# A change to a kernel

A Trainium2 kernel in Tile. Each change is traced through the code before it is run; then its result is given, and at the end why.

## The inputs

From the reference program:

~~~python
kernel_name = 'mk_sandwich_d2_jaxref_r8_4a3301'
~~~

The reference program's inputs, by name, type and shape:

~~~text
L0_attn_x: float32 [2, 1024, 128]
L0_attn_Wq: float32 [512, 128]
L0_attn_Wk: float32 [512, 128]
L0_attn_Wv: float32 [1024, 128]
L0_ffn_gate_w: float32 [8, 128]
L0_ffn_w1: float32 [8, 128, 128]
L0_ffn_b1: float32 [8, 128]
L0_ffn_w2: float32 [8, 128, 128]
L0_ffn_b2: float32 [8, 128]
L0_ffn_w3: float32 [8, 128, 128]
L0_ffn_b3: float32 [8, 128]
L0_ffn_sw1: float32 [256, 128]
L0_ffn_sw2: float32 [256, 128]
L0_ffn_sw3: float32 [128, 256]
L1_attn_Wq: float32 [128, 128]
L1_attn_bq: float32 [128]
L1_attn_Wk: float32 [128, 128]
L1_attn_bk: float32 [128]
L1_attn_Wv: float32 [128, 128]
L1_attn_bv: float32 [128]
L1_attn_Wo: float32 [128, 128]
L1_attn_bo: float32 [128]
L1_ffn_wqkv: float32 [2, 128, 1536]
L1_ffn_q_scale: float32 [2, 64]
L1_ffn_k_scale: float32 [2, 64]
L1_ffn_wo: float32 [2, 512, 128]
L1_ffn_ln_g: float32 [2, 128]
L1_ffn_ln_b: float32 [2, 128]
L1_ffn_w1: float32 [2, 128, 682]
L1_ffn_b1: float32 [2, 682]
L1_ffn_w2: float32 [2, 341, 128]
L1_ffn_b2: float32 [2, 128]
~~~

## The kernel

This version passes the check below. Parts that the changes do not touch are left out, as marked.

~~~python
from contextlib import ExitStack
from itertools import chain
import numpy as np
import concourse.bass as bass
import concourse.tile as tile
from concourse import mybir
from concourse._compat import with_exitstack
F32 = mybir.dt.float32
F32R = mybir.dt.float32r
F16 = mybir.dt.float16
BF16 = mybir.dt.bfloat16
I32 = mybir.dt.int32
AF = mybir.ActivationFunctionType
ALU = mybir.AluOpType
AX = mybir.AxisListType
PSUM = bass.MemoryType.PSUM
ENGINES = [getattr(mybir.EngineType, n) for n in ("PE", "DVE", "Activation", "Pool")]
B, N, D = 2, 1024, 128
NT = N // 128
# ... lines 20 to 23 left out
class Core:
    def __init__(self, tc, A):
        self.tc, self.nc, self.A = tc, tc.nc, A
        self.last = {}
        self.side = []
    def pool(self, name, bufs, side, **kw):
        return self.tc.tile_pool(name=name, bufs=bufs, side=side, reuse_waits="tile", **kw)
    def psum(self, name, bufs):
        return self.tc.tile_pool(name=name, bufs=bufs, space=PSUM, reuse_waits="tile")
    def f(self, ap):
        return ap.bitcast(F32)
    def mm3(self, out, lh, ll, rh, rl, start=True, stop=True, **kw):
        mm = self.nc.tensor.matmul
        mm(out, lh, rh, start=start, stop=False, **kw)
        mm(out, lh, rl, start=False, stop=False, **kw)
        mm(out, ll, rh, start=False, stop=stop, **kw)
# ... lines 40 to 47 left out
        for _ in range(3):
# ... lines 49 to 52 left out
    def exp_tables(self, after=None):
# ... lines 54 to 57 left out
    def ln_stats(self, pool, src, T=NT, newton=False):
        nc = self.nc
        st = pool.tile([128, T, 6], F32, name="ln_st")
# ... lines 61 to 84 left out
    def ln_to(self, pool, dst, src, mv, rstd, scalar=False):
        if scalar:
            T = len(dst)
# ... lines 88 to 124 left out
    def ln_steps(self, pool, dst, src, per=2):
        nc, T = self.nc, len(dst)
        st = pool.tile([128, T, 6], F32, name="ln_st")
# ... lines 128 to 146 left out
    def add_ln_steps(self, pool, X, src, T, t0, per=2):
# ... lines 148 to 150 left out
    def transposed_steps(self, ps_pool, xn, c, hi, lo, copy=None):
        s = slice(512 * c, 512 * c + 512)
        ps = self.transposed(ps_pool, xn, c)
# ... lines 154 to 160 left out
    def add_ln(self, pool, X, src, T=NT, t0=0, y=None, scalar=False):
# ... lines 162 to 171 left out
        ps = ps_pool.tile([128, 512], F32, name="sm")
# ... lines 173 to 183 left out
def phase1(k, X):
    nc, A = k.nc, k.A
    H, R = 8, 64
    QSCALE = 16.0
    MSCALE = 64.0
    with ExitStack() as es:
        pool = lambda name, bufs: es.enter_context(k.pool(name, bufs, "left"))
        wp = pool("p1w", 1)
        xp = pool("p1x", 1)
        x2 = pool("p1y", 2)
        qp = pool("p1q", 2)
        pp = pool("p1p", 2)
# ... lines 196 to 208 left out
        V = [[wp.tile([128, NT, 2, D + 1], F16, name=f"V{i}{n}") for n in "hl"] for i in range(2)]
# ... lines 210 to 214 left out
        S = {}
        def tokens(b):
            xn = tp.tile([128, NT, D], F32, name="xn")
            xTh, xTl = x2.tile([128, N], F16, name="xTh"), x2.tile([128, N], F16, name="xTl")
            for c in range(2):
                src = X[:, NT * b + 4 * c : NT * b + 4 * c + 4, :]
                dst = [xn[:, 4 * c + t, :] for t in range(4)]
# ... lines 222 to 226 left out
                hi, _ = k.split_r(xTh[:, s], xTl[:, s], k.transposed(ps_sm, xn, c))
# ... lines 228 to 231 left out
        def project(pair, which):
            b, a = pair // 4, pair % 4
            xTh, xTl = S["x", b]
# ... lines 235 to 240 left out
            hi, lo = qp.tile([128, N], F16, name=n + "h"), qp.tile([128, N], F16, name=n + "l")
            S[n, pair] = hi, lo
            scaled(hi, lo, flat(ps), QSCALE / VSCALE)
        def values_of(pair, c):
            b, a = pair // 4, pair % 4
            xTh, xTl = S["x", b]
# ... lines 247 to 255 left out
        rows = (slice(0, 64), slice(64, 128))
        def maxima(n):
            u, i = n // 8, n % 8
            pair, t, c = u // 2, 4 * (u % 2) + i // 2, i % 2
# ... lines 260 to 280 left out
        def scores(n):
            u, j = n // 8, n % 8
            pair, c = u // 2, u % 2
            (qh, ql), (kh, kl), m = S["q", pair], S["k", pair], S["m", u]
            ks, qs = slice(128 * j, 128 * j + 128), slice(512 * c, 512 * c + 512)
            st = big()
# ... lines 287 to 293 left out
            hl = pp.tile([128, 2, 2, 512], F16, name="hl", bufs=18)
            nc.scalar.copy(hl[:, 0], p)
            S["lo"] = nc.gpsimd.tensor_tensor(hl[:, 1], p, hl[:, 0], ALU.subtract)
            S["p", n] = hl
        def values(n):
            u, i = n // 8, n % 8
            pair, c, e = u // 2, u % 2, i % 2
# ... lines 301 to 304 left out
            for j in range(NT):
                hl = S["p", 8 * u + j]
                k.mm3(po, hl[:, 0, e, ts], hl[:, 1, e, ts], vh[:, j, e, :], vl[:, j, e, :], start=j == 0, stop=j == NT - 1)
        def accumulate(n):
            u, i = n // 8, n % 8
            pair, c, e = u // 2, u % 2, i % 2
            b, h, t = pair // 4, 2 * (pair % 4) + e, 4 * c + i // 2
            po = S.pop(("u", n))
# ... lines 313 to 325 left out
        steps = B * H // 2 * 16
# ... lines 327 to 331 left out
        for _ in tokens(0):
# ... lines 333 to 342 left out
        done = 0
        ahead = 12
        lag = 9
# ... lines 346 to 383 left out
def phase2(k, X):
    nc, A = k.nc, k.A
    E = 8
    with ExitStack() as es:
# ... lines 388 to 394 left out
        work = lambda: gp.tile([128, NT, 128], F32, name="work")
# ... lines 396 to 400 left out
        W = {}
# ... lines 402 to 409 left out
        S = {}
        def tokens(b, xp):
# ... lines 412 to 416 left out
            xTh = xp.tile([128, N], F32R, name="xTh")
            xTl = xp.tile([128, N], F32R, name="xTl")
# ... lines 419 to 427 left out
        def gates(b, xp):
# ... lines 429 to 434 left out
            bc = lambda ap: ap.unsqueeze(2).to_broadcast([128, NT, E])
# ... lines 436 to 447 left out
            other = sc.unsqueeze(2).to_broadcast([128, NT, E, E])
            nc.vector.tensor_tensor(cmp, other, mine, ALU.is_gt)
            nc.vector.tensor_tensor(c2, other, mine, ALU.is_equal)
            yield
            nc.vector.tensor_tensor(c2, c2, k.tri.unsqueeze(1).to_broadcast([128, NT, E, E]), ALU.mult)
            nc.vector.tensor_tensor(cmp, cmp, c2, ALU.add)
            rank = gp.tile([128, NT, E], F32, name="rank")
            nc.vector.tensor_reduce(rank, cmp, AX.X, ALU.add)
            rows = work()
            nc.gpsimd.memset(rows, 0.0)
            for o in (0, 32):
                nc.vector.tensor_scalar(rows[:, :, o : o + E], rank, 1.5, None, ALU.is_lt)
            nc.vector.tensor_tensor(rows[:, :, 64 : 64 + E], sc, rows[:, :, 0:E], ALU.mult)
            yield
            rT = xp.tile([128, N], F32R, name="rT")
            sT = gp.tile([128, N], F32, name="sT")
            for c in range(2):
                s = slice(512 * c, 512 * c + 512)
                ps = k.transposed(ps_sm, rows, c)
                nc.scalar.copy(rT[0:64, s], ps[0:64, :])
                nc.scalar.copy(sT[64 : 64 + E, s], ps[64 : 64 + E, :])
                yield
            sd = dp.tile([E, N], F32, name="sd")
# ... lines 471 to 475 left out
        def biases():
# ... lines 477 to 480 left out
            nc.vector.tensor_tensor(b3r[32:64, :], b3n[32:64, :], k.f(b3r[32:64, :]), ALU.subtract)
            bc = lambda ap, d: ap.unsqueeze(d).to_broadcast([128, E, D])
            nc.vector.tensor_tensor(b3s, bc(k.f(b3r), 1), bc(k.bsel, 2), ALU.mult)
        sw3 = sp.tile([128, 2, D], F32, name="sw3")
        nc.sync.dma_start(sw3, A["t_sw"][:, 4:6, :])
        for n in ("sw", "w1", "w3"):
            yield from load(sp, n, 4 if n == "sw" else E, work(), nc.gpsimd)
# ... lines 488 to 494 left out
        ps_big = es.enter_context(k.psum("p2b", 3))
        xp = pool("p2z", 2)
        vp = pool("p2v", 2)
        op = pool("p2o", 2)
        wp = pool("p2w", 1)
        x1 = pool("p2y", 1)
        w2 = wp.tile([128, E, D], F32, name="w2")
        nc.sync.dma_start(w2, A["t_w2"])
        def outs(b):
            S[b] += (xp.tile([128, N], F32, name="yT"),)
        wl = lambda n, i: (W[n][0][:, i, :], W[n][1][:, i, :])
        def product(ps, w, hi, lo, start=True):
            for c in range(2):
                s = slice(512 * c, 512 * c + 512)
                k.mm3(ps[:, c, :], *w, hi[:, s], lo[:, s], start=start)
        def tile_of(name, dt=F32, **kw):
            return vp.tile([128, N], dt, name=name, **kw)
        def fetch(b, e):
            if e >= 0:
                sb = tile_of("sb")
                S["dma"] = nc.sync.dma_start(sb, S[b][4][e, :].partition_broadcast(128))
                S["s", b, e] = sb
        def stage_a(b, e):
            xT, xTh, xTl = S[b][:3]
            if e < 0:
                S["x", b, e] = xTh, xTl
                return
            xs = tile_of("xs")
            nc.vector.tensor_tensor(xs, xT, S.pop(("s", b, e)), ALU.mult)
            xh, xl = tile_of("xh", F32R, bufs=3), tile_of("xl", F32R, bufs=3)
            nc.scalar.copy(xh, xs)
            S["xl"] = nc.gpsimd.tensor_tensor(xl, xs, k.f(xh), ALU.subtract)
            S["x", b, e] = xh, xl
        def stage_b(b, e):
            xh, xl = S.pop(("x", b, e))
            p1, p3 = big(), big()
            h = tile_of("h", bufs=3)
            x3 = tile_of("x3")
            if e < 0:
                product(p1, wl("sw", e + 2), xh, xl)
                S["silu"] = nc.scalar.activation(x3, flat(p1), AF.Silu)
                product(p3, wl("sw", e + 4), xh, xl)
                nc.vector.tensor_tensor(h, flat(p3), x3, ALU.mult)
            else:
                product(p1, wl("w1", e), xh, xl)
                S["silu"] = silu = nc.scalar.activation(h, flat(p1), AF.Silu, bias=b1(e))
                if (b, e) == units[-1]:
# ... lines 542 to 545 left out
                product(p3, wl("w3", e), xh, xl, start=False)
            if e >= 0:
                nc.scalar.copy(x3, flat(p3))
            S["h", b, e] = h, x3
        def stage_c(b, e):
            h, x3 = S.pop(("h", b, e))
# ... lines 552 to 556 left out
            if e == -2:
                nc.scalar.copy(yT, flat(p2))
                return
            if e < 0:
                nc.vector.tensor_tensor(yT, flat(p2), yT, ALU.add)
                return
            y = op.tile([128, N], F32, name="y")
            S["mult"] = nc.vector.scalar_tensor_tensor(y, flat(p2), b2(e), x3, ALU.add, ALU.mult)
            (nc.gpsimd if e % 2 else nc.vector).tensor_tensor(yT, yT, y, ALU.add)
        def finish(b):
            yT = S[b][5]
            for c in range(2):
# ... lines 569 to 572 left out
                k.add_ln(xp, X, lambda t: ps[:, t, :], 4, NT * b + 4 * c)
        units = [(b, e) for b in range(B) for e in range(-2, E)]
        n = len(units)
        ahead = chain(tokens(1, x1), gates(1, x1))
        for i in range(-2, n + 3):
            if 0 <= i < n:
                if units[i][1] == -2:
                    outs(units[i][0])
                stage_b(*units[i])
            if 0 <= i - 1 < n:
                stage_c(*units[i - 1])
            if i + 2 < n:
                stage_a(*units[i + 2])
            if 0 <= i + 4 < n:
                fetch(*units[i + 4])
            if i == 2:
                for f in k.later:
                    f(xp)
                k.later.clear()
            if i >= 2:
                next(ahead, 0)
                next(ahead, 0)
            for b in range(B):
                if i - 2 == units.index((b, E - 1)):
                    finish(b)
            if i >= 13:
                k.tick(S["silu"], S["dma"], S["xl"], S["mult"])
                k.tick(S["silu"], S["dma"], S["xl"], S["mult"])
def phase3(k, X):
    nc, A = k.nc, k.A
    G, HD = 4, 8
    with ExitStack() as es:
        pool = lambda name, bufs: es.enter_context(k.pool(name, bufs, "left"))
        cp = pool("p3c", 1)
        xp = pool("p3x", 1)
        ps_sm = k.ps_sm
        work = lambda: xp.tile([128, NT, D], F32, name="work")
        causal = cp.tile([128, 2, 128], BF16, name="causal")
# ... lines 611 to 621 stand in the diff
        bvo = cp.tile([128, 2, D], F32, name="bvo")
        for i, n in enumerate(("bv", "bo")):
# ... lines 624 to 633 stand in the diff
            wqk[n] = h, l
            yield
        wvo = {}
        for n in "vo":
            w = work()[:, 0, :]
            nc.sync.dma_start(w, A["L1_attn_W" + n])
            h = cp.tile([128, D], F32R, name=f"w{n}h")
            l = cp.tile([128, D], F32R, name=f"w{n}l")
            k.split_r(h, l, w)
            wvo[n] = h, l
            yield
        S = {}
        def tokens(b):
            Xb = X[:, NT * b : NT * b + NT, :]
            mv, rstd = k.ln_stats(xp, lambda t: Xb[:, t, :])
            yield
            xn = work()
            xTh = xp.tile([128, N], F32R, name="xTh")
            xTl = xp.tile([128, N], F32R, name="xTl")
            S["x", b] = xTh, xTl
            for c in range(2):
                for t in range(4 * c, 4 * c + 4):
                    k.ln_apply(xn[:, t, :], Xb[:, t, :], mv, rstd, t)
                yield
                ps = k.transposed(ps_sm, xn, c)
                s = slice(512 * c, 512 * c + 512)
                k.split_r(xTh[:, s], xTl[:, s], ps)
                yield
        yield from tokens(0)
        yield "main"
        wp = pool("p3w", 1)
        pp = pool("p3p", 4)
# ... lines 666 to 690 stand in the diff
                ps = ps_sm.tile([128, 4, D], F32, name="sm")
                for i in range(4):
                    ts = slice(512 * c + 128 * i, 512 * c + 128 * i + 128)
                    k.mm3(ps[:, i, :], xTh[:, ts], xTl[:, ts], *wvo["v"])
# ... lines 695 to 782 stand in the diff
            c, j = order[n % 12]
# ... lines 784 to 803 stand in the diff
                S["ot", n] = ot
        def outputs(n):
            if ("ot", n) not in S:
                return
            ot = S.pop(("ot", n))
            u, c = n // 12, order[n % 12][0]
# ... lines 810 to 816 stand in the diff
            nc.vector.tensor_tensor(dst, ps[:, :, :, 0:HD], ri.unsqueeze(3).to_broadcast([128, 4, 4, HD]), ALU.mult)
            if g == G - 1:
                ends.append(finish(b, c))
        ends = []
        def finish(b, c):
            yield
            oh = op.tile([128, 512], F32R, name="oh", bufs=1)
# ... lines 824 to 830 stand in the diff
            nc.vector.tensor_tensor(ps, ps, bvo[:, 1, :].unsqueeze(1).to_broadcast([128, 4, D]), ALU.add)
# ... lines 832 to 872 stand in the diff
    WS = 256.0
    with ExitStack() as es:
        pool = lambda name, bufs: es.enter_context(k.pool(name, bufs, "right"))
        cp = pool("p4c", 1)
        ps_sm = k.ps_sm
        mask = cp.tile([128, 2, 128], BF16, name="mask")
        nc.gpsimd.dma_start(mask, A["c_mask"])
        mask0 = cp.tile([128, 2, 128], BF16, name="mask0")
        nc.gpsimd.dma_start(mask0, A["c_mask0"])
        identb = cp.tile([128, 128], BF16, name="identb")
        nc.gpsimd.tensor_copy(identb, k.ident)
        pick = cp.tile([128, H, 128], F16, name="pick")
        nc.sync.dma_start(pick, A["c_pick4"])
        fac = cp.tile([128, NT], F32, name="fac")
        nc.sync.dma_start(fac, A["c_fac"])
        sh = cp.tile([128, 2, 128], F32, name="sh")
        nc.sync.dma_start(sh, A["c_shift"])
        yield
        Z = [cp.tile([128, 4, 256], F16, name=f"Z{i}") for i in range(2)]
        mz = [cp.tile([128, 128], F16, name=f"mz{i}") for i in range(2)]
        mTs = [cp.tile([128, 128], F16, name=f"mT{i}") for i in range(3)]
        for m in mTs:
            nc.sync.dma_start(m, A["c_rows4"][int(m is mTs[2])])
        for i in range(2):
            nc.sync.dma_start(Z[i], A["c_none"])
            nc.sync.dma_start(mz[i], A["c_none"][:, 0, 0:128])
        F = [cp.tile([128, NT, D], F32, name="F0")]
        yield
        def normalize(b):
            x = [X[:, NT * b + t, :] for t in range(NT)]
            yield from k.ln_steps(cp, [F[b][:, t, :] for t in range(NT)], lambda t: x[t])
        W = {}
        def weights(l, own, work):
            def split(name, shape, src):
                w = work(shape)
                nc.sync.dma_start(w, src)
                yield
                nc.gpsimd.tensor_scalar(w, w, WS, None, ALU.mult)
                yield
                h, lo = own.tile(shape, F16, name=name + "h"), own.tile(shape, F16, name=name + "l")
                nc.scalar.copy(h, w)
                yield
                nc.gpsimd.tensor_tensor(lo, w, h, ALU.subtract)
                return h, lo
            wq = yield from split("wq", [128, 1024], A["L1_ffn_wqkv"][l][:, 0:1024])
            qs = own.tile([128, 2, 2, HD], F32, name="qs")
            nc.sync.dma_start(qs, A["t_qks"][l].partition_broadcast(128))
            tab = own.tile([128, 4, NT, HD], F32, name="tab")
# ... lines 921 to 927 left out
            for j in range(4):
                yield
                nc.gpsimd.tensor_tensor(tab[:, j], tab[:, j], qs[:, j // 2, j % 2, :].unsqueeze(1).to_broadcast([128, NT, HD]), ALU.mult)
# ... lines 931 to 934 left out
            nc.gpsimd.tensor_scalar(col[:, 0:3], col[:, 0:3], WS, None, ALU.mult)
            W[l] = *wq, wo, *w1, w2, col, tab, *wv
        S = {}
        xc = [[cp.tile([128, 1], F16, name=f"xc{b}{n}") for n in "hl"] for b in range(B)]
        late_half = slice(64, 128)
        places = [ps_sm]
        def stage_x(l, b, c):
            hTh = cp.tile([128, 512], F16, name="hTh", bufs=2)
            hTl = cp.tile([128, 512], F16, name="hTl", bufs=2)
# ... lines 944 to 946 left out
            for h, x in zip((hTh, hTl), xc[b]):
                nc.scalar.copy(h[late_half, 0:1], x[late_half] if c else k.zero[late_half])
# ... lines 949 to 951 left out
        def work0(shape):
            t = k.acc.rearrange("p t d -> p (t d)")
            n = int(np.prod(shape[1:]))
            return t[:, :n] if len(shape) == 2 else t[:, :n].rearrange("p (a d) -> p a d", d=D)
        yield from normalize(0)
        yield from weights(0, cp, work0)
# ... lines 958 to 961 left out
        wp = pool("p4w", 1)
        F.append(wp.tile([128, NT, D], F32, name="F1"))
        sp = pool("p4s", 2)
        ps = [es.enter_context(k.psum(f"p4{n}", b)) for n, b in zip("xyz", (3, 3, 1))]
        turn = [6]
        def bank(kind=None):
            turn[0] = (turn[0] + 1) % 7
            return ps[turn[0] // 3].tile([128, 512], F32, name="b1")
        class FromBank:
            tile = staticmethod(lambda shape, dt, name: bank())
        def from_bank(shape, dt):
            t = bank()
            if dt == F16:
                t = t.bitcast(F16)
            return t[:, :shape[1]]
        from_sm = lambda shape, dt: ps_sm.tile(shape, dt, name="sm")
# ... lines 978 to 983 left out
        RV = 6
        RK = 5
        K, V, Vs = [None] * RK, [None] * RV, [None] * RV
        for i in reversed(range(RV)):
            if i < RK:
                K[i] = wp.tile([128, H, 192], F16, name=f"K{i}")
            V[i] = wp.tile([128, H, HD + 1], F32, name=f"V{i}")
            Vs[i] = wp.tile([128, H, HD + 1], F32, name=f"Vs{i}")
        xm = [wp.tile([128, 64], F32, name=f"xm{b}") for b in range(B)]
# ... lines 993 to 995 left out
        engine = lambda n, i: ENG[n] if SPAN[0] <= i < SPAN[1] else EDGE.get(n, ENG[n])
        eng = lambda n, i=8: {"a": nc.scalar, "d": nc.vector, "p": nc.gpsimd}[engine(n, i)]
        def cpy(n, dst, src, i=8):
            (nc.scalar.copy if engine(n, i) == "a" else eng(n, i).tensor_copy)(dst, src)
        keep = k.tc.keep_in_program_order
        heads = lambda ap: ap.rearrange("p (h d) -> p h d", d=HD)
        where = lambda i: (i // 16, i // 8 % 2, i % 8)
        pair = lambda ap: ap.rearrange("p (a e) d -> p a (e d)", e=2)
# ... lines 1004 to 1007 left out
        def stage_a(i):
            l, b, t = where(i)
            wqh, wql, tab = W[l][0], W[l][1], W[l][7]
            hTh, hTl = S["h", l, b, t // 4]
            ts = slice(128 * (t % 4), 128 * (t % 4) + 128)
            rot = ep.tile([128, 2, H, HD], F32, name="rot", bufs=3)
            t2 = ep.tile([128, 2, H, HD], F32, name="t2")
            sq = sq_place
            for j in range(2):
                pj = bank("a")
                js = slice(512 * j, 512 * j + 512)
                k.mm3(pj, hTh[:, ts], hTl[:, ts], wqh[:, js], wql[:, js])
                pv = heads(pj)
                nc.scalar.activation(sq[:, j], pv, AF.Square)
                bc = lambda ap, m: ap.unsqueeze(1).to_broadcast([128, H, m])
                nc.vector.tensor_tensor(rot[:, j], pv, bc(tab[:, 2 * j, t, :], HD), ALU.mult)
                halves = lambda ap: ap.rearrange("p h (e d) -> p h e d", e=2)
                sin = tab[:, 2 * j + 1, t, :].rearrange("p (e d) -> p e d", e=2).unsqueeze(1).to_broadcast([128, H, 2, 32])
                nc.vector.tensor_tensor(halves(t2[:, j]), halves(pv)[:, :, ::-1, :], sin, ALU.mult)
            S["a", i] = rot, t2, sq
        def stage_a1(i):
            rot, t2, sq = S.pop(("a", i))
            for j in (1, 0):
                eng("ra" if j else "rb", i).tensor_tensor(rot[:, j], rot[:, j], t2[:, j], ALU.add)
# ... lines 1032 to 1035 left out
        def stage_a2(i):
# ... lines 1037 to 1040 left out
            exp = nc.scalar.activation(y, z, AF.Exp, scale=-0.5)
# ... lines 1042 to 1094 left out
        def stage_c(i):
# ... lines 1096 to 1102 left out
            for a in range(4):
                for w in range(2):
                    for e, pg in enumerate(pgs):
                        r = slice(64 * e, 64 * e + 64)
                        nc.tensor.matmul(
# ... lines 1108 to 1112 left out
                            tile_position=(64 * e, 64 * w),
# ... lines 1114 to 1117 left out
            if t < NT - 1:
                dst = K[(i + 1) % RK][:, :, 0:64]
# ... lines 1120 to 1129 left out
        def stage_d(i):
# ... lines 1131 to 1134 left out
            for g in range(2):
                st = bank("d").rearrange("p (h w n) -> p h w n", h=4, w=2)
# ... lines 1137 to 1146 left out
        def stage_e(i):
# ... lines 1148 to 1150 left out
            for g in range(2):
                po = bank("e")[:, : 4 * (HD + 1)].rearrange("p (h d) -> p h d", d=HD + 1)
                for j in range(4):
                    for w in range(2):
                        nc.tensor.matmul(
# ... lines 1156 to 1160 left out
                            tile_position=(0, 64 * w),
# ... lines 1162 to 1182 left out
        def stage_g(l, b, t0, T, last):
# ... lines 1184 to 1218 left out
            nc.scalar.activation(hg, ps[:, :n], AF.Identity, scale=col[:, 7:8], bias=col[:, 8:9])
            gh = sp.tile([128, 512], F16, name="gh", bufs=1)[:, :n]
            gl = sp.tile([128, 512], F16, name="gl", bufs=1)[:, :n]
            nc.scalar.activation(gh, ps[:, :n], AF.Identity, scale=col[:, 7:8], bias=col[:, 8:9])
            (nc.vector if last else eng("gl")).tensor_tensor(gl, hg, gh, ALU.subtract)
            yield
            ges = []
            for i in range(3):
                pg = bank("g")[:, :n]
                k.mm3(pg, w1h[:, 3 + i, :], w1l[:, 3 + i, :], gh, gl)
                ge = sp.tile([128, 512], F32, name="ge", bufs=3)[:, :n]
                gelu = nc.scalar.activation(ge, pg, AF.Gelu, bias=col[:, 3 + i : 4 + i], scale=1 / WS)
                k.chain("tables", [gelu.ins])
                ges.append(ge)
            k.exp_tables(gelu)
            yield
            for i, u in enumerate(ges):
                pa = bank("g")[:, :n]
                k.mm3(pa, w1h[:, i, :], w1l[:, i, :], gh, gl)
                nc.vector.scalar_tensor_tensor(u, pa, col[:, i : i + 1], u, ALU.add, ALU.mult)
# ... lines 1239 to 1245 left out
            nc.scalar.activation(yT, py, AF.Identity, bias=col[:, 6:7], scale=1 / WS)
# ... lines 1247 to 1250 left out
            nc.vector.tensor_tensor(F[b][:, g, :], x[:, g, :], ps, ALU.add)
            if l == 1:
# ... lines 1253 to 1259 left out
                nc.vector.tensor_tensor(F[b][:, g, :], F[b][:, g, :], X[:, NT * b + t0 : NT * b + t0 + T, :], ALU.add)
                dst = k.out[b].rearrange("(t p) d -> p t d", p=128)[:, g, :]
                nc.sync.dma_start(dst, F[b][:, g, :])
# ... lines 1263 to 1268 left out
        def advance():
            gens[:] = [g for g in gens if k.in_line(next, g, 0) is None]
        def later(steps):
            while True:
                with ExitStack() as after:
                    for ins in (k.last["tables"], S["kl"].ins, S["kd"].ins):
                        after.enter_context(k.tc.issue_after(ins))
                    if next(steps, steps) is steps:
# ... lines 1277 to 1279 left out
        while i < 32 + late[-1] or gens:
            if i == 2:
                gens.append(normalize(1))
            if i == 3:
                own = es.enter_context(k.pool("p4v", 1, "right"))
            if i == 7:
                gens.append(later(weights(1, own, lambda shape: own.tile(shape, F32, name=f"w{shape[1]}"))))
            for step in ("b0", "a2", "b2", "c2", "a", "e1", "d", "x", "a1", "gated", "f", "start", "c", "gated", "e", "b1"):
                if step == "gated":
                    advance()
                elif step == "start":
                    n = i - late[-1]
                    if n in ENDS:
                        l, b, t = where(n)
                        T = n - ([-1] + ENDS)[ENDS.index(n)]
                        gens.append(stage_g(l, b, t - T + 1, T, n >= LAST))
# ... lines 1296 to 1299 left out
                else:
                    j = names.index(step)
# ... lines 1302 to 1305 left out
def tile_kernel(ctx: ExitStack, tc: tile.TileContext, A, out, first=1, last=4):
    nc = tc.nc
    k = Core(tc, A)
    const = ctx.enter_context(tc.tile_pool(name="const", bufs=1))
    X = const.tile([128, B * NT, D], F32, name="X")
    tokens = lambda t: A["L0_attn_x"].rearrange("b (t p) d -> p (b t) d", p=128)[:, t, :]
    for c in range(2):
        t = slice(4 * c, 4 * c + 4)
        nc.sync.dma_start(X[:, t, :], tokens(t))
    k.ident = const.tile([128, 128], F32, name="ident")
    nc.sync.dma_start(k.ident, A["c_ident"])
    k.ident16 = const.tile([128, 128], F16, name="ident16")
    nc.vector.tensor_copy(k.ident16, k.ident)
# ... lines 1319 to 1322 left out
    k.one = const.tile([128, 1], F32, name="one")
# ... lines 1324 to 1327 left out
    k.ps_sm = ctx.enter_context(tc.tile_pool(name="ps_sm", bufs=1, space=PSUM))
    def rest(eng):
        t = slice(NT, B * NT)
        eng.dma_start(X[:, t, :], tokens(t))
        eng.dma_start(k.tri, A["c_tri"])
        eng.dma_start(k.bsel, A["c_bsel"])
# ... lines 1334 to 1339 left out
    gens = [f(k, X) for f in (phase1, phase2, phase3, phase4)[first - 1 : last]]
# ... lines 1341 to 1344 left out
    for i, g in enumerate(gens):
        while not ready[i]:
            prepare(i)
        def tick(*after):
            with ExitStack() as es:
                for ins in after:
                    es.enter_context(tc.issue_after(ins.ins))
                prepare(i + 1)
        k.tick = tick
        for _ in g:
            pass
    if k.later:
        with k.pool("rest", 1, "left") as pool:
            for f in k.later:
                f(pool)
    for b in () if last == 4 else range(B):
        nc.sync.dma_start(out[b].rearrange("(t p) d -> p t d", p=128), X[:, NT * b : NT * b + NT, :])
def consts():
    c = {}
    c["c_ident"] = np.eye(128, dtype=np.float32)
    sel = np.zeros((128, 8, 128), np.float32)
    bsel = np.zeros((128, 8), np.float32)
    for e in range(8):
        sel[[e, 32 + e], e, :] = 1
        bsel[[e, 32 + e], e] = 1
    c["c_sel"], c["c_bsel"] = sel, bsel
    tri = np.tril(np.ones((8, 8), np.float32), -1)
    c["c_tri"] = np.ascontiguousarray(np.broadcast_to(tri, (128, 8, 8)))
# ... lines 1373 to 1379 stand in the diff
            for i in range(3):
                p = np.float16(rest)
# ... lines 1382 to 1397 stand in the diff
    ok = (j >= q % 64) & (j <= q % 64 + 64)
    ok0 = ok & ((q >= 64) | (j >= 64))
    for n, o in (("c_mask", ok), ("c_mask0", ok0)):
        m = np.where(o, np.float32(0), np.float32(NEG))
        c[n] = np.ascontiguousarray(np.stack([m, m.T], 1))
    away = np.zeros((128, 128), np.float32)
    away[64:] = np.where(ok[:64], 0, -AWAY)
    away[8, :64] = -AWAY
    pick = away[:, None, :] + np.eye(128, 8, dtype=np.float32)[:, :, None]
    c["c_pick4"] = np.ascontiguousarray(pick.astype(np.float16))
    c["c_none"] = np.zeros((128, 4, 256), np.float16)
    r4 = np.zeros((2, 128, 128), np.float32)
    r4[:, 64 + np.arange(128) % 64, np.arange(128)] = AWAY
    r4[1, 8, :64] = AWAY
    c["c_rows4"] = r4.astype(np.float16)
    sh = np.zeros((128, 2, 128), np.float32)
    sh[np.arange(127), 0, np.arange(1, 128)] = 1
    sh[127, 1, 0] = 1
    c["c_shift"] = sh
    half = np.arange(0, 64, 2, dtype=np.float32)
    inv = np.float32(1.0) / np.float32(10000.0) ** (half / np.float32(64))
    fr = np.arange(N, dtype=np.float32)[:, None] * inv[None, :]
    fr = np.concatenate([fr, fr], 1).astype(np.float64)
    base = np.concatenate([half, half]).astype(np.float64)
    base = (base + 25.6) / 89.6
    power = (np.arange(N) - 512) / 32.0
    mid = (np.arange(NT) * 128 + 32 - 512) / 32.0
    ex = np.rint(np.log2(base)[None, :] * mid[:, None])
    rel = base[None, :] ** power[:, None] * np.repeat(2.0 ** -ex, 128, 0)
    sign = np.where(np.arange(64) < 32, -1.0, 1.0)[None, :]
    tabs = [8 * np.cos(fr) * rel, 8 * np.sin(fr) * sign * rel, np.cos(fr) / rel, np.sin(fr) * sign / rel]
    c["c_rope"] = np.stack(tabs).astype(np.float32)
    step = np.ones((NT, 64))
    step[:-1] = 2.0 ** (ex[1:] - ex[:-1])
    c["c_fac"] = np.ascontiguousarray(np.concatenate([step, step], 1).T.astype(np.float32))
    return c
def layouts(inputs):
    a = {n: np.asarray(v) for n, v in inputs.items()}
    c = {}
    for n in ("w1", "w2", "w3"):
        c["t_" + n] = a["L0_ffn_" + n].transpose(2, 0, 1)
    sw1, sw2 = (a["L0_ffn_" + n].reshape(2, 128, 128).transpose(2, 0, 1) for n in ("sw1", "sw2"))
    sw3 = a["L0_ffn_sw3"].reshape(128, 2, 128).transpose(2, 1, 0)
    c["t_sw"] = np.concatenate([sw1, sw2, sw3], 1)
# ... lines 1442 to 1451 stand in the diff
    c["t_f2"] = pad(a["L1_ffn_w2"].transpose(0, 2, 1)).reshape(2, 128, 3, 128).transpose(0, 3, 2, 1)
    col = pad(a["L1_ffn_b1"].reshape(2, 2, 341)).reshape(2, 6, 128)
    col = np.concatenate([col, np.stack([a["L1_ffn_" + n] for n in ("b2", "ln_g", "ln_b")], 1)], 1)
    c["t_col4"] = col.transpose(0, 2, 1)
    qk = np.stack([a["L1_ffn_q_scale"], a["L1_ffn_k_scale"]], 1)
    c["t_qks"] = np.stack([qk, np.roll(qk, 32, 2)], 2)
    c["t_gb"] = np.concatenate([a["L0_ffn_" + n] for n in ("gate_w", "b1", "b2", "b3")], 0).T
    return {n: np.ascontiguousarray(v) for n, v in c.items()}
def kernel(**inputs):
    import concourse.bacc as bacc
    from concourse.bass_utils import run_bass_kernel_spmd
    nc = bacc.Bacc("TRN2", target_bir_lowering=False, num_devices=1)
    arrays, aps = {}, {}
    for name, a in {**inputs, **layouts(inputs), **consts()}.items():
        a = np.ascontiguousarray(a)
        arrays["in_" + name] = a
        aps[name] = nc.dram_tensor("in_" + name, a.shape, mybir.dt.from_np(a.dtype), kind="ExternalInput").ap()
    out = nc.dram_tensor("out_0", (B, N, D), F32, kind="ExternalOutput").ap()
    with tile.TileContext(nc, schedule_with_timeline_sim=True) as tc:
        tile_kernel(tc, aps, out)
    r = run_bass_kernel_spmd(nc, [arrays], core_ids=[0])
    return r.results[0]["out_0"]
~~~

## The check

Each version is built for the chip and then run in the instruction-level simulator with its race detector on. The run must end, and the outputs must be finite and agree with the reference within bounds. A version can fail by a data race, a semaphore race, a deadlock, NaN or inf, wrong values, a read of memory that it has not written, or a refusal by the build. The simulator fills memory that was never written with NaN and refuses most reads of bytes that still belong to an earlier tile. Tile gives a tile its slot at its first write; tiles of one tag take their slots in the order in which the code first writes them, while other ready work may be reordered; a deadlock over slots is found when the kernel is built. The race detector takes semaphore waits and drains, with what follows from them, as order. Queue order serves between TensorE's matmuls and transposes, except in the row-tile case below; on another engine it does not order a compute instruction's write after an earlier compute instruction's read, whatever the distance. It also counts as data races, when nothing orders them, two engines on one PSUM bank and 32-partition quadrant, reads included; two matmuls from different row tiles of one tiling mode into one bank and quadrant; and two Pool instructions in which different Q7 cores both read or both write the same 16 partitions, the cores being counted from each operand's start partition. A wait on an engine's compute instruction covers its earlier compute instructions. Most reads of SBUF or PSUM bytes last written under another tensor's name are refused, padding included.

## Change 1, to the kernel above

~~~diff
--- before.py
+++ after.py
@@ -611,11 +611,11 @@
         nc.gpsimd.dma_start(causal, A["c_causal"])
         identb = cp.tile([128, 128], BF16, name="identb")
         nc.vector.tensor_copy(identb, k.ident)
-        pick = cp.tile([128, 4], F32, name="pick")
-        nc.sync.dma_start(pick, A["c_pick3"])
-        both = cp.tile([128, G * (HD + 1)], F32, name="both")
-        nc.sync.dma_start(both, A["c_both3"])
-        bias = cp.tile([96, 2, G], F32, name="bias")
+        low = cp.tile([128, 2], F32, name="low")
+        nc.sync.dma_start(low, A["c_low3"])
+        heads = cp.tile([128, G * (HD + 1)], F32, name="heads")
+        nc.sync.dma_start(heads, A["c_heads3"])
+        bias = cp.tile([128, 2, G], F32, name="bias")
         nc.sync.dma_start(bias, A["t_bqk3"])
         scale = HD**-0.5
         nc.vector.tensor_scalar(bias[:, 0, :], bias[:, 0, :], scale, None, ALU.mult)
@@ -624,10 +624,10 @@
             nc.sync.dma_start(bvo[:, i, :], A["L1_attn_" + n].partition_broadcast(128))
         wqk = {}
         for i, n in enumerate("qk"):
-            w = work().rearrange("p t d -> p (t d)")[:, : G * 96].rearrange("p (g m) -> p g m", g=G)
+            w = work().rearrange("p t d -> p (t d)")[:, : G * 128].rearrange("p (g m) -> p g m", g=G)
             nc.sync.dma_start(w, A["t_wqk3"][:, i])
-            h = cp.tile([128, G, 96], F32R, name=n + "wh")
-            l = cp.tile([128, G, 96], F32R, name=n + "wl")
+            h = cp.tile([128, G, 128], F32R, name=n + "wh")
+            l = cp.tile([128, G, 128], F32R, name=n + "wl")
             if n == "q":
                 nc.vector.tensor_scalar(w, w, scale, None, ALU.mult)
             k.split_r(h, l, w)
@@ -666,25 +666,23 @@
         op = pool("p3r", 2)
         qp = pool("p3q", 3)
         vp = pool("p3v", 1)
-        pz = es.enter_context(k.psum("p3z", 3))
-        pb = es.enter_context(k.psum("p3b", 3))
+        pz = es.enter_context(k.psum("p3z", 1))
+        pb = es.enter_context(k.psum("p3b", 2))
         ps_u = es.enter_context(k.psum("p3u", 1))
         turn = [0, 0]
-        def bank():
+        def pair():
             turn[0] += 1
-            other = turn[0] * 3 % 6 < 3 and not turn[1]
-            return pz.tile([128, 512], F32, name="bankz") if other else pb.tile([128, 512], F32, name="bank")
-        of = (vp, wp)
-        V = [of[i].tile([128, NT, 16, HD + 1], F32, name=f"V{i}") for i in range(2)]
-        V16 = [of[i].tile([128, NT, 16, 32], F16, name=f"W{i}") for i in range(2)]
-        mx = wp.tile([128, G, NT, 32], F16, name="mx")
-        nc.sync.dma_start(mx, A["c_mx3"])
+            if turn[0] % 3 == 1 and not turn[1]:
+                return pz.tile([128, 2, 512], F32, name="pairz")
+            return pb.tile([128, 2, 512], F32, name="pair")
+        V = [p.tile([128, NT, 16, 32], F32, name=f"V{i}") for i, p in enumerate((vp, wp))]
+        mx = [wp.tile([128, NT, 128], F16, name=f"mx{i}") for i in range(2)]
         mx2 = wp.tile([128, 2, 4, 4], F16, name="mx2")
         ao = [k.acc, wp.tile([128, NT, D], F32, name="ao")]
         for i in range(2):
+            nc.gpsimd.memset(mx[i], 0.0)
+            nc.gpsimd.memset(V[i][:, :, :, HD:32], 0.0)
             nc.gpsimd.memset(V[i][:, :, :, HD : HD + 1], 1.0)
-            nc.gpsimd.memset(V16[i][:, :, :, HD:32], 0.0)
-            nc.gpsimd.memset(V16[i][:, :, :, HD : HD + 1], 1.0)
         def values_of(b):
             xTh, xTl = S["x", b]
             for c in range(2):
@@ -695,88 +693,67 @@
                 for i in range(4):
                     hd = lambda ap: ap.rearrange("p (h d) -> p h d", d=HD)
                     nc.vector.tensor_tensor(V[b][:, 4 * c + i, :, 0:HD], hd(ps[:, i, :]), hd(bvo[:, 0, :]), ALU.add)
-                v, h = V[b][:, 4 * c : 4 * c + 4, :, 0:HD], V16[b][:, 4 * c : 4 * c + 4]
-                nc.scalar.copy(h[:, :, :, 0:HD], v)
-                nc.gpsimd.tensor_tensor(h[:, :, :, HD + 1 : 2 * HD + 1], v, h[:, :, :, 0:HD], ALU.subtract)
                 yield
         def make(u, n):
             b, g = u // G, u % G
             xTh, xTl = S["x", b]
             wh, wl = wqk[n]
             i = 0 if n == "q" else 1
-            stk = qp.tile([128, N], F16, name=n + "st", bufs=3 if n == "q" else 1)
-            S["dma"] = nc.sync.dma_start(stk[96:128, :], A["c_rows3"][i, g])
-            bc = bias[:, i, g : g + 1]
-            lo = slice(32, 64) if n == "q" else slice(64, 96)
+            ps = pair()
             for c in range(2):
                 s = slice(512 * c, 512 * c + 512)
-                ps = bank()
-                k.mm3(ps[:96, :], wh[:, g, :], wl[:, g, :], xTh[:, s], xTl[:, s])
-                nc.scalar.activation(stk[:96, s], ps[:96, :], AF.Identity, bias=bc)
-                nc.vector.scalar_tensor_tensor(stk[lo, s], ps[lo, :], bc[lo, :], stk[lo, s], ALU.add, ALU.subtract)
-            if n == "k":
-                kz = qp.tile([128, 4, N], F16, name="kz")
-                for a in range(4):
-                    if u and a < 2:
-                        S["kz"] = nc.gpsimd.tensor_scalar(kz[:, a, :], stk, pick[:, a : a + 1], None, ALU.mult)
-                    else:
-                        nc.vector.tensor_scalar(kz[:, a, :], stk, pick[:, a : a + 1], None, ALU.mult)
-                stk = kz
+                k.mm3(ps[:, c, :], wh[:, g, :], wl[:, g, :], xTh[:, s], xTl[:, s])
+            t = qp.tile([128, N], F32, name="t", bufs=2)
+            nc.scalar.activation(t, ps.rearrange("p c n -> p (c n)"), AF.Identity, bias=bias[:, i, g : g + 1])
+            hi = qp.tile([128, N], F16, name="hi", bufs=1)
+            stk = qp.tile([128, N], F16, name=n + "st")
+            eng = nc.gpsimd if u else nc.vector
+            eng.tensor_scalar(hi, t, low[:, i : i + 1], None, ALU.mult)
+            S["stk"] = eng.tensor_tensor(stk, t, hi, ALU.subtract)
+            for a in range(4):
+                S["dma"] = nc.sync.dma_start(stk[32 * a + 24 : 32 * a + 32, :], A["c_rows3"][i, g, a])
             S[n, u] = stk
-        units = []
-        for t in range(NT):
-            for e in range(t // 4 + 1):
-                m = {1: 4, 2: 2}.get(t + 1 - 4 * e, 1)
-                units += [(t, e, a, m) for a in range(0, 4, m)]
+        row = lambda a: slice(32 * a, 32 * a + 32)
+        def products(l, r, w, mask=None, at=0):
+            for a0 in (0, 2):
+                ps = pair()
+                for e in range(2):
+                    d = row(a0 + e)
+                    nc.tensor.matmul(ps[:, e, :w], l[d, :], r[d, :], start=True, stop=mask is None, tile_position=(d.start, 0))
+                for e in range(2 if mask is not None else 0):
+                    nc.tensor.matmul(ps[:, e, at : at + 128], identb, mask, start=False, stop=True)
+                yield slice(a0, a0 + 2), ps[:, :, :w]
+        units = [(t, e) for t in range(NT) for e in range(t // 4 + 1)]
         def max_pass(u, i):
-            t, e, a0, m = units[i]
+            t, e = units[i]
             n = 128 * min(4, t + 1 - 4 * e)
-            ps = bank().rearrange("p (a n) -> p a n", a=m)
-            q0, kz = S["q", u], S["k", u]
-            diag = e == t // 4
-            for a in range(m):
-                nc.tensor.matmul(
-                    ps[:, a, :n], q0[:, 128 * t : 128 * t + 128], kz[:, a0 + a, 512 * e : 512 * e + n], start=True, stop=not diag
-                )
-                if diag:
-                    nc.tensor.matmul(ps[:, a, n - 128 : n], identb, causal[:, 0, :], start=False, stop=True)
-            if e == 0:
-                out = mx[:, u % G, t, :].rearrange("p (a r) -> p a r", r=8)[:, a0 : a0 + m, 6]
-            else:
-                out = mx2[:, u % 2, t - 4, a0 : a0 + m]
-            S["max"] = nc.vector.tensor_reduce(out, ps[:, :, :n], AX.X, ALU.max, negate=True)
+            q0, kst = S["q", u], S["k", u]
+            mask = causal[:, 0, :] if e == t // 4 else None
+            out = mx2[:, u % 2, t - 4, :] if e else mx[u % 2][:, t, 30::32]
+            for a, ps in products(q0[:, 128 * t : 128 * t + 128], kst[:, 512 * e : 512 * e + n], n, mask, n - 128):
+                S["max"] = nc.vector.tensor_reduce(out[:, a], ps, AX.X, ALU.max, negate=True)
         def max_rows(u, c):
             if c:
-                m = mx[:, u % G, 4:8, :].rearrange("p t (a r) -> p t a r", r=8)[:, :, :, 6]
+                m = mx[u % 2][:, 4:8, 30::32]
                 nc.vector.tensor_tensor(m, m, mx2[:, u % 2, :, :], ALU.min)
-            ps = bank()
-            for t in range(4 * c, 4 * c + 4):
-                s = slice(128 * (t % 4), 128 * (t % 4) + 128)
-                nc.tensor.matmul(ps[96:128, s], mx[:, u % G, t, :], k.ident16, start=True, stop=True, tile_position=(0, 96))
-            nc.scalar.copy(S["q", u][96:128, 512 * c : 512 * c + 512], ps[96:128, :])
+            ps = pair()[:, 0, :]
+            q = S["q", u][:, 512 * c : 512 * c + 512]
+            nc.tensor.matmul(ps, k.ident16, q, start=True, stop=False)
+            for i in range(4):
+                nc.tensor.matmul(ps[:, 128 * i : 128 * i + 128], mx[u % 2][:, 4 * c + i, :], k.ident16, start=False, stop=i == 3)
+            nc.scalar.copy(q, ps)
         order = [(0, j) for j in range(4)] + [(1, j) for j in range(8)]
         def scores(n):
             u = n // 12
             c, j = order[n % 12]
-            q1, kz = S["q", u], S["k", u]
+            q1, kst = S["q", u], S["k", u]
             s = max(512 * c, 128 * j)
             w = 512 * c + 512 - s
-            diag = j >= 4 * c
             pt = pp.tile([128, 4, 512], F32, name="pt")
-            m = {128: 4, 256: 2}.get(w, 1)
-            for a0 in range(0, 4, m):
-                st = bank().rearrange("p (a n) -> p a n", a=m)
-                for a in range(m):
-                    nc.tensor.matmul(st[:, a, :w], kz[:, a0 + a, 128 * j : 128 * j + 128], q1[:, s : s + w], start=True, stop=not diag)
-                    if diag:
-                        nc.tensor.matmul(st[:, a, :128], identb, causal[:, 1, :], start=False, stop=True)
-                S["exp"] = nc.scalar.activation(pt[:, a0 : a0 + m, :w], st[:, :, :w], AF.Exp)
-            hl = None
-            if n % 2 == 0:
-                hl = pp.tile([128, 2, 4, 512], F16, name="hl", bufs=2)
-                nc.scalar.copy(hl[:, 0, :, :w], pt[:, :, :w])
-                nc.gpsimd.tensor_tensor(hl[:, 1, :, :w], pt[:, :, :w], hl[:, 0, :, :w], ALU.subtract)
-            S["p", n] = pt, hl, s, w
+            mask = causal[:, 1, :] if j >= 4 * c else None
+            for a, ps in products(kst[:, 128 * j : 128 * j + 128], q1[:, s : s + w], w, mask):
+                S["exp"] = nc.scalar.activation(pt[:, a, :w], ps, AF.Exp)
+            S["p", n] = pt, s, w
         def values(n):
             u = n // 12
             b, g = u // G, u % G
@@ -784,20 +761,16 @@
             if j == 0:
                 S["o"] = ps_u.tile([128, 512], F32, name="pu")
             po = S["o"]
-            pt, hl, s, w = S.pop(("p", n))
-            parts = [(V[b], lambda a: pt[:, a, :w])]
-            if hl is not None:
-                parts = [(V16[b], lambda a, i=i: hl[:, i, a, :w]) for i in (1, 0)]
-            for i, (v, of_head) in enumerate(parts):
-                for a in reversed(range(4)):
-                    nc.tensor.matmul(
-                        po[32 * a : 32 * a + v.shape[3], s - 512 * c : 512],
-                        v[:, j, 4 * g + a, :],
-                        of_head(a),
-                        start=j == 0 and i == 0,
-                        stop=j == 4 * c + 3 and i == len(parts) - 1,
-                        tile_position=(0, 32 * a),
-                    )
+            pt, s, w = S.pop(("p", n))
+            for a in reversed(range(4)):
+                nc.tensor.matmul(
+                    po[32 * a : 32 * a + 32, s - 512 * c : 512],
+                    V[b][:, j, 4 * g + a, :],
+                    pt[:, a, :w],
+                    start=j == 0,
+                    stop=j == 4 * c + 3,
+                    tile_position=(0, 32 * a),
+                )
             if j == 4 * c + 3:
                 ot = op.tile([128, 512], F32, name="ot")
                 nc.scalar.copy(ot, po)
@@ -810,7 +783,7 @@
             b, g = u // G, u % G
             ps = ps_sm.tile([128, 4, 4, HD + 1], F32, name="sm")
             for i in range(4):
-                nc.tensor.matmul(ps[:, i, :, :], ot[:, 128 * i : 128 * i + 128], both, start=True, stop=True)
+                nc.tensor.matmul(ps[:, i, :, :], ot[:, 128 * i : 128 * i + 128], heads, start=True, stop=True)
             ri = op.tile([128, 4, 4], F32, name="ri")
             nc.vector.reciprocal(ri, ps[:, :, :, HD])
             dst = ao[b][:, 4 * c : 4 * c + 4, 32 * g : 32 * g + 32].rearrange("p t (a d) -> p t a d", d=HD)
@@ -824,7 +797,7 @@
             ol = op.tile([128, 512], F32R, name="ol", bufs=1)
             k.split_r(oh, ol, k.transposed(ps_sm, ao[b], c))
             yield
-            ps = bank().rearrange("p (t d) -> p t d", d=D)
+            ps = pair()[:, 0, :].rearrange("p (t d) -> p t d", d=D)
             for i in range(4):
                 ts = slice(128 * i, 128 * i + 128)
                 k.mm3(ps[:, i, :], oh[:, ts], ol[:, ts], *wvo["o"])
@@ -832,41 +805,38 @@
             k.add_ln(op, X, lambda t: ps[:, t, :], 4, NT * b + 4 * c, y=ps, scalar=b * c == 1)
         groups = B * G
         steps = groups * 12
-        todo = [(u, i) for u in range(groups) for i in range(len(units))]
-        half = [t for t, *_ in units].index(4) - 1
-        ahead = 12
+        half = [t for t, _ in units].index(4) - 1
+        ahead, lag = 10, 2
         for n in "qk":
             make(0, n)
-        done = 0
         later = chain(tokens(1), values_of(1))
         put = lambda f, *args: k.in_line(f, *args, line="line3")
         rows = []
-        for m in range(-ahead, steps + 8):
+        for m in range(-ahead, steps + lag + 4):
             if m == -ahead + 3:
                 list(values_of(0))
             if m >= 18:
                 next(later, 0)
-            turn[1] = int(m >= steps - 14)
+            turn[1] = int(m >= steps - 8)
             if 0 <= m < steps:
                 put(scores, m)
-            u = m + ahead
             for unit in rows:
                 put(max_rows, *unit)
-            rows = [(u // 12 - 1, 1)] if u % 12 == 0 and 12 <= u < steps + 12 else []
-            if 0 <= m - 4 < steps:
-                put(values, m - 4)
-            while done < len(todo) and done < (u + 1) * len(units) / 12:
-                put(max_pass, *todo[done])
-                done += 1
-                if todo[done - 1][1] == half:
-                    rows.append((todo[done - 1][0], 0))
-            if u % 12 in (3, 5) and u // 12 + 1 < groups:
-                put(make, u // 12 + 1, "q" if u % 12 == 3 else "k")
+            rows = []
+            if 0 <= m - lag < steps:
+                put(values, m - lag)
+            u, i = (m + ahead) // 12, (m + ahead) % 12
+            if u < groups:
+                put(max_pass, u, i)
+                if i in (half, 11):
+                    rows.append((u, int(i == 11)))
+                if i in (3, 5) and u + 1 < groups:
+                    put(make, u + 1, "q" if i == 3 else "k")
             ends[:] = [e for e in ends if put(next, e, 0) is None]
-            if 0 <= m - 5 < steps:
-                put(outputs, m - 5)
+            if 0 <= m - lag - 1 < steps:
+                put(outputs, m - lag - 1)
             if m >= 54:
-                k.tick(S["exp"], S["max"], S["dma"], S["kz"])
+                k.tick(S["exp"], S["max"], S["dma"], S["stk"])
 def phase4(k, X):
     nc, A = k.nc, k.A
     H, HD, HID = 8, 64, 341
@@ -1373,7 +1343,6 @@
     tok = np.arange(N)
     slopes = (np.float32(2.0) ** np.float32(-0.5)) ** np.arange(1, 17, dtype=np.float32)
     rows = np.zeros((2, 4, 4, 8, N), np.float16)
-    mx = np.zeros((128, 4, NT, 4, 8), np.float16)
     for g in range(4):
         for a in range(4):
             rest = np.float64(slopes[4 * g + a]) * 64
@@ -1382,16 +1351,14 @@
                 rest -= np.float64(p)
                 rows[0, g, a, 2 * i], rows[0, g, a, 2 * i + 1] = -2.0 * (tok // 128), p
                 rows[1, g, a, 2 * i], rows[1, g, a, 2 * i + 1] = p, tok / 64.0
-                mx[:, g, :, a, 2 * i], mx[:, g, :, a, 2 * i + 1] = -2.0 * np.arange(NT), p
             rows[1, g, a, 6] = 1
-    c["c_rows3"] = rows.reshape(2, 4, 32, N)
-    c["c_mx3"] = mx.reshape(128, 4, NT, 32)
-    c["c_pick3"] = (np.arange(128)[:, None] // 8 % 4 == np.arange(4)).astype(np.float32)
-    both = np.zeros((128, 4, 9), np.float32)
+    c["c_rows3"] = rows
+    part = np.arange(128) % 32 // 8
+    c["c_low3"] = np.stack([part == 1, part == 2], 1).astype(np.float32)
+    heads = np.zeros((128, 4, 9), np.float32)
     for a in range(4):
-        both[32 * a + np.arange(9), a, np.arange(9)] = 1
-        both[32 * a + 9 + np.arange(8), a, np.arange(8)] = 1
-    c["c_both3"] = both.reshape(128, 36)
+        heads[32 * a + np.arange(9), a, np.arange(9)] = 1
+    c["c_heads3"] = heads.reshape(128, 36)
     up = np.where(np.arange(128)[None, :] > np.arange(128)[:, None], np.float32(NEG), np.float32(0))
     c["c_causal"] = np.ascontiguousarray(np.stack([up, up.T], 1))
     q, j = np.arange(128)[:, None], np.arange(128)[None, :]
@@ -1442,10 +1409,11 @@
     wqk = np.stack([a["L0_attn_" + n].reshape(512, 128) for n in ("Wq", "Wk")])
     c["t_wqk"] = wqk.transpose(2, 0, 1)
     c["t_wv"] = a["L0_attn_Wv"].reshape(8, 128, 128).transpose(2, 0, 1)
-    w = np.stack([a["L1_attn_" + n].reshape(128, 4, 1, 32) for n in ("Wq", "Wk")], 1)
-    c["t_wqk3"] = np.repeat(w, 3, 3).reshape(128, 2, 4, 96)
-    w = np.stack([a["L1_attn_" + n].reshape(4, 32) for n in ("bq", "bk")])
-    c["t_bqk3"] = np.concatenate([w, w, w], 2).transpose(2, 0, 1)
+    three = lambda v: np.concatenate([v, v, v, np.zeros_like(v)], -1)
+    w = np.stack([a["L1_attn_" + n].reshape(128, 4, 4, 8) for n in ("Wq", "Wk")], 1)
+    c["t_wqk3"] = three(w).reshape(128, 2, 4, 128)
+    w = np.stack([a["L1_attn_" + n].reshape(4, 4, 8) for n in ("bq", "bk")])
+    c["t_bqk3"] = three(w).reshape(2, 4, 128).transpose(2, 0, 1)
     pad = lambda v: np.concatenate([v, np.zeros((*v.shape[:-1], 384 - v.shape[-1]), v.dtype)], -1)
     w1 = a["L1_ffn_w1"].reshape(2, 128, 2, 341)
     c["t_f1"] = pad(w1).reshape(2, 128, 6, 128)
~~~

### Trace

1. Hunks in order.
 - Constants: `pick`/`both` become `low` [128,2] and `heads` [128,36]; `bias` grows to 128 partitions; `wqk` tiles go from 96 to 128 columns per group.
 - PSUM: `bank()` becomes `pair()`, a [128,2,512] F32 tile; `pz` has 1 buffer, `pb` 2. `V` widens to 32 columns in F32, `V16` goes, and `mx` becomes two [128,8,128] F16 tiles.
 - `make`: one F32 `t`, an F16 `hi`, one `stk`, four small DMAs; `kz` goes.
 - `products`: K=32 row tiles, used by `max_pass` and `scores`; `max_rows` becomes an accumulation into a full bank.
 - `values`: one F32 path.
 - Loop: `ahead, lag = 10, 2`.
 - Host arrays: `c_rows3`, `c_low3`, `c_heads3`, `t_wqk3`, `t_bqk3`.

2. Host layouts. `three(w)` turns [128,2,4,4,8] into [128,2,4,4,32], reshaped to [128,2,4,128]. Each head a owns partitions 32a..32a+31: three copies of its 8 dims, then 8 zero rows. The bias goes [2,4,4,32] to [2,4,128], transposed to [128,2,4], matching the tile. The `work()` slice needs 512 of 1024 columns. All shapes agree.

3. Does `make` form the three-term product? `eng.tensor_scalar(hi, t, low[:, i : i + 1], ...)` leaves 0 except part 1 (q) or part 2 (k), where `hi` is fp16(t). Then `stk = t - hi` gives q = [h, l, h, 0] and k = [h, h, l, 0], so the dot product is hh + lh + hl. Rows 24..31 are zero until `dma_start(stk[32 * a + 24 : 32 * a + 32, :], A["c_rows3"][i, g, a])`, [8,1024] on both sides, all F16. Tile orders that overlapping write after `tensor_tensor`. On Pool, `hi` is written and read on the same 128 partitions, so no core reads another's. The operands are SBUF, so Pool is legal; the PSUM read is the ScalarE activation, over two banks.

4. PSUM space: `ps_sm` 1 bank, `pz` 1×2, `pb` 2×2, `ps_u` 1: 8 banks, the whole memory. Each matmul of `make` writes `ps[:, c, :]` and each row-tile matmul of `products` writes `ps[:, e, :w]`, at most 512 fp32, so one bank. It fits exactly.

5. Do row tiles collide? In `products`, e=0 uses row tile 32·a0 into the first bank of the pair and e=1 uses 32·(a0+1) into the second. The Trainium skill's PSUM page forbids different row tiles in one bank; here they sit in different banks. The next a0=2 takes a new pair, and a slot comes back only after its DVE or ScalarE reader, whose wait covers both matmuls. The mask matmul `identb` is full-array, not another row tile of the same mode, and follows in the queue in the same bank. Each bank has one `start=True` for its row-tile product, and the mask adds afterwards with `start=False`. The collision suspicion has no bank to act on.

6. Masks. Max pass t=5, e=1: n=256, mask at 128..255, the diagonal block. t=5, e=0: n=512, no mask. t=2, e=0: n=384, mask at 256. In scores c=1, j=6: s=768, w=256, mask at 0. All diagonal.

7. `max_rows`. `30::32` gives columns 30, 62, 94, 126: row 6 of each head's last eight, which host code makes 0 in q and 1 in k. `memset(mx[i], 0.0)` covers the other columns before they are read. `k.ident16` times q starts the bank at 512 columns; four `start=False` products add mx transposed into 128-column pieces. Result: q unchanged in exact fp16, with the negative maximum in rows 30+32a. The alibi rows survive, as they are part of q. `scalar.copy(q, ps)` comes after the PE reads. For t≥4, mx and mx2 are combined by `ALU.min` of negated maxima, which is right.

8. Loop timing. Units: 4 + 8 = 12, `half` = 3. `max_pass(u,3)` runs at m = 12u−7, `max_rows(u,0)` at 12u−6, `scores` for c=0 from 12u. `max_pass(u,11)` runs at 12u+1, `max_rows(u,1)` at 12u+2, scores with c=1 from 12u+4. Max units for t≥4 read only q columns 512 and up, so the early rewrite of the first half does not disturb them. First trip m=−10 is unit (0,0), after both `make(0, n)`.

9. Is `xTh` replaced too early? `xp` has one buffer. `make(3,"k")` falls at u=2, i=5, m=19. `tokens(1)` begins at m=18 with statistics; m=19 applies the norm; the first write of the new `xTh` is at m=20. So the last reader of batch 0 is coded before that write, by one trip. `make(4,"q")` is at m=29, after the m=22 split of c=1. `mx[u % 2]` and the three q and k slots have retired readers: q(u+1) is made at 12u−7, while q(u−2) is last read at 12u−13.

10. Values and end. `pt` has 4 buffers and lives from m to m+2. `po` is full: V's columns 9..31 are zeroed by `memset(V[i][:, :, :, HD:32], 0.0)`, column 8 set to 1, columns 0..7 written by `values_of(0)` at m=−7. Column tiles start separate quadrants. `values(95)` is at steps+1, `outputs` at steps+2, and `finish` needs three `next` calls, at steps+3, +4, +5; the range ends at steps+5 inclusive. Batch 0 ends at m=53, before the first `k.tick` at 54.

11. Space. `qp` shrinks from 32768 to 22528 bytes and `pp` loses 16384 (`hl`). `vp` gains 3584, `wp` 5632, `cp` about 2048. The net falls; only the prelude's `cp` grows, beside phase 2, whose total cannot be formed from printed lines.

12. Slots and names. `pair` cycles pairz, pair, pair, and each result has its reader before the next request needs its slot, so no wait cycle appears. `bank`, `both`, `pick`, `kz` and `V16` have no printed use left in phase 3. `S["stk"]` is a Pool instruction by m=54, so `k.tick` still holds Pool back.

13. Weighing: no fault found. The riskiest new access is row-tile pairs into PSUM, closed by `ps[:, e, :w]` giving each tile its own bank; next is `xTh` at m=19 against m=20. The remaining doubt is phase 2 space and unseen scheduling. The forecast is a pass.

Verdict before the run: it passes the check (chance of passing: 77 in 100).

### Result

The version passed the check. It also gave the right result on a Trainium2 chip.

## Why change 1 passed

A near version failed with a data race:

~~~text
PsumBankConflict: PSUM bank conflict (core 0): PE WRITE(pair_7994) and the earlier PE WRITE(pair_7994) both use PSUM bank 5, partitions 0-31, and nothing orders them: the earlier instruction is PE instruction #9822 and engine PE is only synchronized with PE instructions through #9816. PSUM collision: two Tensor Engine matmuls from different row tiles (stationary operands at SBUF partitions 0 and 64, tiling mode 32x128) write the same PSUM bank quadrant (partitions 0-127 and 0-127) without ordering. The PE array runs different row tiles of one tiling mode concurrently; on trn2 this is NRT error 1004 (PSUM_COLLISION) at 4 or more fp32 columns per matmul and silently wrong sums at 1-2 columns.
[cut]
~~~

From that version to this one (the hunks that bear on the fault; 2 others are left out):

~~~diff
--- before.py
+++ after.py
@@ -716,20 +716,12 @@
         row = lambda a: slice(32 * a, 32 * a + 32)
         def products(l, r, w, mask=None, at=0):
-            for a0 in (0, 2) if w > 256 else (0,):
+            for a0 in (0, 2):
                 ps = pair()
-                for c in range(1 if w > 256 else 2):
-                    for e in range(2):
-                        a = a0 + 2 * c + e
-                        nc.tensor.matmul(
-                            ps[:, e, w * c : w * c + w], l[row(a), :], r[row(a), :], start=True, stop=mask is None,
-                            tile_position=(32 * a, 0),
-                        )
-                    for e in range(2 if mask is not None else 0):
-                        o = w * c + at
-                        nc.tensor.matmul(ps[:, e, o : o + 128], identb, mask, start=False, stop=True)
-                if w > 256:
-                    yield slice(a0, a0 + 2), ps[:, :, :w]
-                else:
-                    yield None, ps[:, :, : 2 * w].rearrange("p e (c n) -> p e c n", c=2)
+                for e in range(2):
+                    d = row(a0 + e)
+                    nc.tensor.matmul(ps[:, e, :w], l[d, :], r[d, :], start=True, stop=mask is None, tile_position=(d.start, 0))
+                for e in range(2 if mask is not None else 0):
+                    nc.tensor.matmul(ps[:, e, at : at + 128], identb, mask, start=False, stop=True)
+                yield slice(a0, a0 + 2), ps[:, :, :w]
         units = [(t, e) for t in range(NT) for e in range(t // 4 + 1)]
         def max_pass(u, i):
~~~

The riskiest novelty is the use of 32-row tiles in `products`. The kernel before the change multiplied all 128 partitions against a masked `kz`, so its score matmuls had no differing row tiles.

Now heads `a0` and `a0 + 1` sit at row tiles 32 apart. What keeps them apart is `ps[:, e, :w]` under `for a0 in (0, 2):` with `ps = pair()`: one row tile per bank for each pair, and a fresh pair for the other two heads.

The near version packed four heads into one pair when `w` was at most 256. With `a = a0 + 2 * c + e` and output `ps[:, e, w * c : w * c + w]`, bank e took row tiles 32e and 32(2 + e). For e = 0 these are partitions 0 and 64, as in the message: one `pair_7994`, bank 5, mode 32x128. Disjoint columns did not help.

In that version every call with `w` at most 256 is on the diagonal, so `identb` matmuls stood between the two in the queue. The race detector took no order from them either.

The rule is in the message and on the skill's PSUM page: different row tiles of one tiling mode may not write one bank and quadrant unordered.

The trace in hindsight. Step 5 decided it: different row tiles go to different banks, and a pair returns only after its reader.

Step 12 is false in part: "`pair` cycles pairz, pair, pair". From m = 88 (`m >= steps - 8`, steps = 96) `turn[1]` is 1, and every request takes `pair`, two buffers. Its conclusion stands.

The other sums hold when recounted: 8 banks, 12 units, m = 19 against m = 20, 22528 bytes, and `finish` ending at steps + 5.

Step 11 left the phase 2 total open because lines are left out, and step 13 carried that doubt with unseen scheduling. The successful build and run settle both for this version. The chip run also gave the right result.

To carry over. When a matmul is cut into row tiles and several heads share a PSUM tile, list the row tile and bank of each write. Two row tiles of one tiling mode in one bank and quadrant need real ordering; disjoint columns do not supply it, nor, to the race detector, does a full-array matmul between them in the queue.
